# A change to a kernel

A Trainium2 kernel in raw Bass. Each change is traced through the code before it is run; then its result is given, and at the end why.

## The inputs

From the reference program:

~~~python
kernel_name = 'mk_gnn_resnorm_d4_gnn_r64_590b6a'
~~~

The reference program's inputs, by name, type and shape:

~~~text
x: float32 [50000, 256]
src: int32 [25000]
dst: int32 [25000]
edge_type_16: int32 [25000]
edge_type_24: int32 [25000]
edge_weight: float32 [25000]
L0_gnn_W: float32 [256, 512]
L0_gnn_gamma: float32 [256]
L0_gnn_beta: float32 [256]
L1_gnn_W1: float32 [16, 64, 4, 4]
L1_gnn_root1: float32 [256, 256]
L1_gnn_bias1: float32 [256]
L1_gnn_W2: float32 [16, 64, 4, 4]
L1_gnn_root2: float32 [256, 256]
L1_gnn_bias2: float32 [256]
L2_gnn_relation_emb: float32 [24, 256]
L2_gnn_fc_w: float32 [256, 512]
L2_gnn_fc_b: float32 [256]
L3_gnn_W1: float32 [256, 256]
L3_gnn_b1: float32 [256]
L3_gnn_W2: float32 [256, 256]
L3_gnn_b2: float32 [256]
~~~

## The kernel

This version passes the check below. Parts that the changes do not touch are left out, as marked.

~~~python
from contextlib import ExitStack
import numpy as np
import concourse.bass as bass
from concourse import mybir
F32 = mybir.dt.float32
BF16 = mybir.dt.bfloat16
F16 = mybir.dt.float16
I32 = mybir.dt.int32
ALU = mybir.AluOpType
ACT = mybir.ActivationFunctionType
AX = mybir.AxisListType
P = 128
# ... lines 13 to 15 left out
RING = 8
# ... lines 17 to 21 left out
ITEMS = ITEM_CHUNKS * P
R1, R2 = 16, 24
GROUP = 32
K3 = 3 * GROUP
EPS = 1e-5
FAR = 1 << 20
assert EP * EC == N_EDGES and max(R1, R2) < GROUP
OTHER, NODE, KIND, WEIGHT = range(4)
LOAD, STORE, LAST = range(3)
class Graph:
    def __init__(self, sb, name):
        self.meta = sb(f"{name}_meta", [P, ITEMS, 4], F32)
# ... lines 34 to 62 left out
def row_of(eng, graph, field, item):
    return eng.value_load(graph.table[0:1, field, bass.ds(item, 1)], min_val=0, max_val=ALL_ROWS - P)
def load_groups(eng, graph):
    return eng.value_load(graph.groups[0:1, 0:1], min_val=1, max_val=-(-MAX_ITEMS // RING))
def move_tiles(sp, graph, s, tiles, source, result, target, later=(), lead=0):
# ... lines 68 to 70 left out
    def rows_of(n, field, first_item):
        sp.load(regs[n], graph.table[0:1, field, bass.ds(first_item, RING)])
        return [sp.snap(r, min_val=0, max_val=ALL_ROWS - P) for r in regs[n]]
    def load(stream, row, slot, used=None):
# ... lines 75 to 77 left out
        sp.dma_start(buffer[:, slot, :], origin[bass.ds(row, P), :]).then_inc(loaded[slot], 16)
# ... lines 79 to 92 left out
    with sp.Fori(0, groups) as g:
        rows = rows_of("store", STORE, g * RING)
        next_rows = {n: rows_of(n, LOAD, (g + 1) * RING + n) for n in leads}
        for k in range(RING):
# ... lines 97 to 102 left out
            sp.dma_start(target[bass.ds(rows[k], P), :], result[:, k, :]).then_inc(s["stored"][k], 16)
# ... lines 104 to 112 left out
def gather_rows(pool, graph, s, index, gathered, source, extra=0, more=None):
# ... lines 114 to 122 left out
    def gather(item, slot):
        pool.tensor_copy(index[:, slot, :], graph.meta[:, bass.ds(item, 1), OTHER].bitcast(I32))\
# ... lines 125 to 127 left out
        pool.indirect_dma_start(gathered[:, slot, 0:D], None, source[0:N_NODES, :],
                                bass.IndirectOffsetOnAxis(ap=index[:, slot, :], axis=0),
# ... lines 130 to 169 left out
class Constants:
    def __init__(self, sb):
        self.iota16 = sb("iota16", [P, TILES + 1], F16)
# ... lines 173 to 184 left out
        self.before = sb("before", [P, P], BF16)
        self.not_before = sb("not_before", [P, P], BF16)
def make_constants(nc, c):
    with Phase(nc, "const") as ph:
        made, numbered, spared = ph.sem("made"), ph.sem("numbered"), ph.sem("spared")
        with nc.Block() as block:
            @block.vector
            def _(dve):
# ... lines 193 to 195 left out
                chain.step(dve.tensor_scalar(c.spare[:], c.spare_i[:], float(P), float(ROWS), ALU.mult, ALU.add))
            @block.gpsimd
            def _(pool):
                chain = Chain(pool, made)
                loose = dict(allow_small_or_imprecise_dtypes=True, channel_multiplier=0)
                pool.iota(c.iota16[:], [[1, TILES + 1]], 0, **loose)
                pool.iota(c.iota[:], [[1, TILES + 1]], 0, **loose)
                pool.iota(c.iota_kind[:], [[0, 3], [1, GROUP]], 0, **loose)
# ... lines 204 to 207 left out
                for t in (c.ident, c.ident_b, c.before, c.zeros_b, c.zero_row):
# ... lines 209 to 211 left out
                for t in (c.ident, c.ident_b):
                    chain.step(pool.affine_select(out=t[:], in_=t[:], compare_op=ALU.not_equal, fill=1.0, base=0,
                                                  pattern=[[-1, P]], channel_multiplier=1))
                chain.step(pool.affine_select(out=c.before[:], in_=c.before[:], compare_op=ALU.is_ge, fill=1.0,
# ... lines 216 to 218 left out
def sort_edges(nc, c, arrays, graphs, item_records):
    src, dst, kind16, kind24, weight = arrays
    HALF = RING // 2
    with Phase(nc, "sort") as ph:
# ... lines 223 to 247 left out
        with nc.Block() as block:
            @block.sync
            def _(sp):
# ... lines 251 to 254 left out
                for o in range(2):
                    sp.dma_start(item_records[o].rearrange("(p i) f -> p i f", p=P), graphs[o].meta[:])\
# ... lines 257 to 259 left out
            def _(dve):
# ... lines 261 to 263 left out
                for o in range(2):
# ... lines 265 to 268 left out
                    dve.tensor_copy(rec[:, o, :, NODE], local_i[:, o, :])
                dve.tensor_copy(rec[:, 1, :, KIND], raw[:, 2, :])
                dve.tensor_copy(rec[:, 0, :, KIND], raw[:, 3, :])
# ... lines 272 to 275 left out
                def make(column, k, sem):
                    for o in range(2):
                        a = dve.snap(column + o * (EC + 1)) if not isinstance(column, int) else column + o * (EC + 1)
                        dve.tensor_scalar(onehot[0:EP, o, k, :], c.iota16[0:EP, :], flat(bucket)[:, bass.ds(a, 1)], None,
                                          ALU.is_equal).then_inc(sem, 1)
                with dve.Fori(0, EC // RING) as g:
                    for k in range(RING):
                        dve.wait_ge(s_hist, (g * RING + k) * 2 + 2)
                        make(g * RING + k, k, s_hot)
                dve.wait_ge(s_hist, 2 * (EC + RING))
                for o in range(2):
                    b = graphs[o].buckets
                    chain.step(dve.tensor_scalar(b["int"][:], hist[o][:], float(P - 1), None, ALU.add))
                    chain.step(dve.tensor_single_scalar(b["int2"][:], b["int"][:], 7, op=ALU.logical_shift_right))
                    chain.step(dve.tensor_scalar(b["count"][:], b["int2"][:], 1.0, None, ALU.max))
                    chain.step(dve.tensor_tensor_scan(b["end"][:], c.ones_row[:], b["count"][:], 0.0, ALU.mult, ALU.add))
# ... lines 292 to 294 left out
                make(0, 0, s_hot2)
                with dve.Fori(0, EC // RING) as g:
                    for half in range(2):
                        step = g * 2 + half
                        for q in range(HALF):
                            k = half * HALF + q
                            column = g * RING + k
                            make(column + 1, (k + 1) % RING, s_hot2)
                            for o in range(2):
                                a = dve.snap(column + o * (EC + 1))
                                dve.wait_ge(s_rank, column * 2 + (o + 1))
                                dve.scalar_tensor_tensor(junk[0:EP, o, :], c.iota[0:EP, :], flat(bucket)[:, bass.ds(a, 1)],
                                                         rank[o][0:EP, :], ALU.is_equal, ALU.mult,
# ... lines 308 to 316 left out
                        dve.scalar_tensor_tensor(place[:, half], lane_i[:, half], float(ITEMS), item_i[:, half],
                                                 ALU.mult, ALU.add).then_inc(s_placed, 1)
            @block.scalar
            def _(act):
                act.wait_ge(s_rec, 1)
                with act.Fori(0, EC // RING) as g:
                    for half in range(2):
# ... lines 324 to 326 left out
                        act.copy(slot_rec[:, half], rec[:, :, bass.ds(column, HALF), :]).then_inc(s_staged, 1)
            @block.tensor
            def _(pe):
# ... lines 330 to 344 left out
                with pe.Fori(0, EC // RING) as g:
                    for k in range(RING):
                        column = g * RING + k
                        for o in range(2):
                            pe.wait_ge(s_hot2, column * 2 + (o + 1))
                            pe.matmul(rank[o][0:EP, :], c.before[0:EP, 0:EP], onehot[0:EP, o, k, :], start=False,
# ... lines 351 to 356 left out
            def _(pool):
                for g in graphs:
                    pool.memset(g.meta[:, :, KIND:], 0.0).then_inc(s_empty, 1)
                    pool.memset(g.meta[:, :, NODE], -1.0)
                    pool.memset(g.meta[:, :, OTHER].bitcast(I32), FAR).then_inc(s_empty, 1)
# ... lines 362 to 364 left out
                def scatter(step, half):
# ... lines 366 to 369 left out
                    for q in range(HALF):
                        for o in range(2):
                            pool.indirect_dma_start(item_records[o][:],
                                                    bass.IndirectOffsetOnAxis(ap=place[:, half, o, q:q + 1], axis=0),
                                                    slot_rec[:, half, o, q, :], None).then_inc(s_out[half], 16)
                def free(half, lap):
                    pool.wait_ge(s_out[half], lap * out_per_half)
# ... lines 377 to 386 left out
def make_items(nc, c, graphs, item_records, item_rows):
    with Phase(nc, "items") as ph:
# ... lines 389 to 399 left out
        with nc.Block() as block:
            @block.vector
            def _(dve):
                chain = Chain(dve, s_v)
                for o in range(2):
                    b = graphs[o].buckets
                    n = TILES
                    for q in range(ITEM_CHUNKS):
                        item = c.item_id[:, q:q + 1]
                        chain.step(dve.tensor_scalar(junk[:, 0:n], b["end"][:, 0:n], item, 0.0, ALU.is_le, ALU.add,
                                                     accum_out=tile_id[:, o, q:q + 1]))
                        for what, out in (("base", base), ("end", end)):
                            chain.step(dve.scalar_tensor_tensor(junk[:, 0:n], c.iota[:, 0:n], tile_id[:, o, q:q + 1],
                                                                b[what][:, 0:n], ALU.is_equal, ALU.mult,
# ... lines 414 to 416 left out
                    chain.step(dve.tensor_scalar(v[:, KEEP, :], tmp[:], 0.0, None, ALU.not_equal))
                    chain.step(dve.tensor_scalar(v[:, LOAD, :], tile_id[:, o, :], float(TILES - 1), float(P), ALU.min, ALU.mult))
                    chain.step(dve.tensor_scalar(v[:, LAST, :], end[:], -1.0, 0.0, ALU.add, ALU.max))
                    chain.step(dve.tensor_tensor(tmp[:], end[:], c.item_id[:], ALU.subtract))
                    chain.step(dve.tensor_scalar(tmp[:], tmp[:], 1.0, None, ALU.is_equal))
                    chain.step(dve.tensor_tensor(tmp2[:], v[:, LOAD, :], c.spare[:], ALU.subtract))
                    chain.step(dve.tensor_tensor(tmp2[:], tmp2[:], tmp[:], ALU.mult))
                    chain.step(dve.tensor_tensor(v[:, STORE, :], tmp2[:], c.spare[:], ALU.add))
                    chain.step(dve.tensor_copy(ints[:, o, :, :], v[:, 0:3, :]))
                    chain.step(dve.tensor_scalar(gi[:, o:o + 1], b["end"][:, n - 1:n], float(RING - 1), None, ALU.add))
# ... lines 427 to 430 left out
            def _(sp):
                for o in range(2):
                    sp.dma_start(graphs[o].meta[:], item_records[o].rearrange("(p i) f -> p i f", p=P)).then_inc(s_in, 16)
# ... lines 434 to 447 left out
def pass_wait(eng, s, sem, value):
    eng.wait_ge(sem, value)
    eng.sem_inc(s["passed"], 1)
def one_hot(dve, c, graph, out, item, weight, sem):
    dve.tensor_scalar(out, c.iota[:, 0:P], graph.meta[:, bass.ds(item, 1), NODE],
                      weight, ALU.is_equal, ALU.mult).then_inc(sem, 1)
class Pair:
    def __init__(self, group, n):
# ... lines 456 to 458 left out
        self.lap = group + n // PAIRS
        self.both = slice(self.slot, self.slot + 2)
    def each(self):
        return [(self.item + q, self.slot + q) for q in range(2)]
# ... lines 463 to 466 left out
def run_pairs(eng, graph, steps):
    groups = load_groups(eng, graph)
    for n in range(-max(ahead for _, ahead in steps), 0):
        for step, ahead in steps:
            if n + ahead >= 0:
                step(Pair(0, n + ahead))
    with eng.Fori(0, groups) as g:
        for n in range(PAIRS):
            for step, ahead in steps:
                step(Pair(g, n + ahead))
class Norm:
# ... lines 478 to 497 left out
    def invert(self, dve, pair):
# ... lines 499 to 504 left out
    def apply(self, act, s, pair, result, values, scale=None):
        pass_wait(act, s, self.shifted, pair.number + 1)
        for _, k in pair.each():
            act.wait_ge(s["stored"][k], (pair.lap + 1) * 16)
            act.activation(result[:, k, :], values[:, k, :], ACT.Identity,
                           scale=(self.scale if scale is None else scale)[:, k:k + 1], bias=self.bias[:, k:k + 1]).then_inc(s["out_ready"], 1)
def mean_layer(nc, c, graph, w, gamma, beta, eps, x_in, x_out):
    with Phase(nc, "l0") as ph:
# ... lines 513 to 521 left out
        for k in ("turned", "made", "a_done", "acc", "xt", "b_done", "products", "scaled", "shifted", "summed"):
            s[k] = ph.sem(k)
        inner, outer = Norm(ph, "inner", eps), Norm(ph, "outer", eps)
        with nc.Block() as block:
# ... lines 526 to 532 left out
            def _(dve):
                def make(pair):
                    for j, k in pair.each():
                        one_hot(dve, c, graph, hot[:, k, :], j, graph.meta[:, bass.ds(j, 1), WEIGHT], s["made"])
                def accumulate(pair):
                    for j, k in pair.each():
                        pass_wait(dve, s, s["a_done"], j + 1)
                        dve.wait_ge(s["acc"], j + 1)
                        dve.scalar_tensor_tensor(agg_t[:, k, :], agg_t[:, (k - 1) % RING, :],
                                                 graph.keep[:, bass.ds(j, 1)], ps_a[k % 2], ALU.mult, ALU.add)\
                            .then_inc(s["acc"], 1)
                        one_hot(dve, c, graph, hot[:, (k + 2) % RING, :], j + 2, graph.meta[:, bass.ds(j + 2, 1), WEIGHT],
                                s["made"])
# ... lines 546 to 548 left out
                def combine(pair):
                    for j, k in pair.each():
                        dve.scalar_tensor_tensor(scaled[:, k, :], products[:, k, :], inner.minus_mean[:, k:k + 1],
                                                 gamma[:], ALU.add, ALU.mult).then_inc(s["scaled"], 1)
                    pair.wait(dve, inner.scaled)
                    for j, k in pair.each():
                        dve.wait_ge(s["scaled"], j + 1)
                        dve.scalar_tensor_tensor(shifted[:, k, :], scaled[:, k, :], inner.scale[:, k:k + 1], beta[:],
                                                 ALU.mult, ALU.add).then_inc(s["shifted"], 1)
                    for j, k in pair.each():
                        dve.wait_ge(s["shifted"], j + 1)
                        dve.scalar_tensor_tensor(summed[:, k, :], shifted[:, k, :], 0.0, x[:, k, :], ALU.max, ALU.add,
# ... lines 561 to 568 left out
                make(Pair(0, 0))
                run_pairs(dve, graph, ((lambda p: inner.invert(dve, p), 1), (centre_inner, 2), (combine, 1),
                                       (lambda p: outer.invert(dve, p), 0), (lambda p: outer.shift(dve, p), 0),
# ... lines 572 to 587 left out
            def _(pe):
                def gather_sum(pair):
                    for j, k in pair.each():
                        pe.wait_ge(s["in_g"][k], (pair.lap + 1) * 16)
                        pe.wait_ge(s["made"], j + 1)
# ... lines 593 to 596 left out
                def turn(pair):
                    for j, k in pair.each():
                        pe.wait_ge(s["in_x"][k], (pair.lap + 1) * 16)
# ... lines 600 to 612 left out
def count_edges(nc, c, graph, node_rows):
    HALF = RING // 2
    with Phase(nc, "count") as ph:
        hot = ph.sb("hot", [P, RING, P], BF16)
        kind = ph.sb("kind", [P, RING, R1], BF16)
# ... lines 618 to 627 left out
        s = {k: ph.sem(k) for k in ("made", "counted", "taken", "zeroed", "passed", "turned", "named", "named_out",
                                    "summed", "hot_t", "kind2", "looked", "own", "shared", "chain", "last")}
        row_in = [ph.sem(f"row{h}") for h in range(2)]
        with nc.Block() as block:
            @block.sync
            def _(sp):
# ... lines 634 to 640 left out
                with sp.Fori(0, (groups + 1) // 2) as pair:
                    for h in range(2):
                        first = sp.snap((pair + 1) * 2 * RING + h * RING, min_val=0, max_val=ITEMS - RING)
                        sp.wait_ge(s["hot_t"], pair * 2 + (h + 1))
                        sp.dma_start(row[:, h], node_rows[bass.ds(first, RING), :].partition_broadcast(P))\
# ... lines 646 to 650 left out
            def _(dve):
                def kinds(out, item, n):
                    return dve.tensor_tensor(out, graph.meta[:, bass.ds(item, n), KIND].unsqueeze(2).broadcast_to([P, n, R1]),
                                             c.iota[:, 0:R1].unsqueeze(1).broadcast_to([P, n, R1]), ALU.is_equal)
                def make(item, half):
                    for q in range(HALF):
                        dve.tensor_scalar(hot[:, half * HALF + q, :], c.iota16[:, 0:P],
                                          graph.meta[:, bass.ds(item + q, 1), NODE], None, ALU.is_equal)
                    kinds(kind[:, half * HALF:(half + 1) * HALF, :], item, HALF).then_inc(s["made"], 1)
# ... lines 660 to 662 left out
                make(0, 0)
                make(HALF, 1)
                with dve.Fori(0, groups) as g:
                    for half in range(2):
                        pass_wait(dve, s, s["counted"], g * 2 + half + 1)
                        make((g + 1) * RING + half * HALF, half)
# ... lines 669 to 671 left out
                for r in range(R1):
                    last = dve.tensor_tensor_scan(total[:, r, :], graph.keep[:], window[:, r, :], 0.0, ALU.mult, ALU.add)
                last.then_inc(s["summed"], 1)
                def look(j, g, h, lap):
                    dve.wait_ge(row_in[h], (lap + 1) * 16)
                    dve.sem_inc(s["passed"], 1)
                    dve.tensor_scalar(hot_t[:, h], row[:, h], c.item_id[:, 0:1], None, ALU.is_equal).then_inc(s["hot_t"], 1)
                    kinds(kind2[:, h], j, RING).then_inc(s["kind2"], 1)
                def take(j, g, h):
# ... lines 681 to 683 left out
                    pass_wait(dve, s, s["own"], g + 1)
                    dve.tensor_reduce(graph.share[:, bass.ds(j, RING)], own[:, h], AX.X, ALU.add).then_inc(s["shared"], 1)
# ... lines 686 to 699 left out
            def _(act):
# ... lines 701 to 706 left out
                with act.Fori(0, groups) as g:
                    for half in range(2):
                        pass_wait(act, s, s["counted"], g * 2 + half + 1)
                        act.copy(window[:, :, bass.ds(g * RING + half * HALF, HALF)],
                                 ps_c[half].rearrange("p (k r) -> p r k", r=R1)).then_inc(s["taken"], 1)
            @block.tensor
            def _(pe):
                for q in range(ITEM_CHUNKS):
                    if q:
                        pe.wait_ge(s["named"], q)
                    pe.transpose(ps_n, graph.meta[:, q * P:(q + 1) * P, NODE], c.ident[:]).then_inc(s["turned"], 1)
                groups = load_groups(pe, graph)
                with pe.Fori(0, groups) as g:
                    for half in range(2):
                        pe.wait_ge(s["made"], g * 2 + half + 1)
                        pe.wait_ge(s["taken"], g * 2 + half + 1)
                        for q in range(HALF):
                            k = half * HALF + q
                            last = pe.matmul(ps_c[half][:, q * R1:(q + 1) * R1], hot[:, k, :], kind[:, k, :],
# ... lines 726 to 729 left out
                with pe.Fori(0, (groups + 1) // 2) as pair:
                    for h in range(2):
                        g = pair * 2 + h
                        pe.load(regs, graph.table[0:1, LAST, bass.ds(g * RING, RING)])
                        pass_wait(pe, s, s["hot_t"], g + 1)
                        for k in range(RING):
                            item = pe.snap(regs[k], min_val=0, max_val=ITEMS - 1)
                            last = pe.matmul(ps_e[h][:, k * R1:(k + 1) * R1], hot_t[:, h, k, :],
                                             total[:, :, bass.ds(item, 1)].rearrange("p r k -> p (r k)"), start=True, stop=True)
                        last.then_inc(s["looked"], 1)
def relation_layer(nc, c, graph, name, root, table, bias, eps, x_in, x_out, residual=None):
    with Phase(nc, name) as ph:
# ... lines 742 to 746 left out
        kind = ph.sb("kind", [P, RING, K3], BF16)
        first = ph.sb("first", [P, RING], F32)
# ... lines 749 to 760 left out
        with nc.Block() as block:
# ... lines 762 to 766 left out
            def _(pool):
                def add_bias(pair):
                    for j, k in pair.each():
                        pool.wait_ge(s["stored"][k], (pair.lap + 1) * 16)
                        pool.sem_inc(s["passed"], 1)
                        if residual is None:
                            pool.wait_ge(s["total"], j + 2)
                            pool.sem_inc(s["passed"], 1)
                            pool.tensor_tensor(biased[:, k, :], total[:, k, :], bias[:], ALU.add).then_inc(s["biased"], 1)
                        else:
                            pool.wait_ge(s["in_res"][k], (pair.lap + 1) * 16)
                            pool.sem_inc(s["passed"], 1)
                            pool.tensor_tensor(biased[:, k, :], res[:, k, :], bias[:], ALU.add).then_inc(s["res_done"], 1)
                gather_rows(pool, graph, s, index, gathered, x_in, more=(add_bias, 0 if residual is None else 3))
            @block.vector
            def _(dve):
                def make_kind(pair):
                    dve.tensor_scalar(first[:, pair.both], graph.keep[:, bass.ds(pair.item, 2)], -1.0, 1.0, ALU.mult, ALU.add)
                    for j, k in pair.each():
                        dve.tensor_scalar(kind[:, k, :], c.iota_kind[:], graph.meta[:, bass.ds(j, 1), KIND], None,
                                          ALU.is_equal).then_inc(s["made_kind"], 1)
                def make_hot(pair):
                    for j, k in pair.each():
                        one_hot(dve, c, graph, hot[:, k, :], j, graph.share[:, bass.ds(j, 1)], s["made_hot"])
                def multiply(pair):
                    if not isinstance(pair.number, int) or pair.number > 0:
                        pass_wait(dve, s, s["message"], pair.item)
                    for j, k in pair.each():
                        dve.wait_ge(s["in_g"][k], (pair.lap + 1) * 16)
# ... lines 796 to 800 left out
                def add_parts(pair):
                    for j, k in pair.each():
                        dve.wait_ge(s["multiplied"], j + 1)
                        dve.tensor_tensor(message[:, k % 4], part[:, k % 2, 0:2, :], part[:, k % 2, 2:4, :], ALU.add)\
                            .then_inc(s["message"], 1)
                def add_up(pair):
                    pass_wait(dve, s, s["b_done"], pair.number + 1)
                    for j, k in pair.each():
                        dve.wait_ge(s["total"], j + 1)
                        dve.scalar_tensor_tensor(total[:, k, :], total[:, (k - 1) % RING, :],
                                                 graph.keep[:, bass.ds(j, 1)], ps_b[k // 2 % 2][:, k % 2, :],
                                                 ALU.mult, ALU.add).then_inc(s["total"], 1)
                def add_residual(pair):
                    pass_wait(dve, s, s["res_done"], pair.item + 2)
                    for j, k in pair.each():
                        dve.wait_ge(s["total"], j + 2)
                        dve.scalar_tensor_tensor(summed[:, k, :], total[:, k, :], 1.0, biased[:, k, :], ALU.mult, ALU.add,
# ... lines 818 to 825 left out
                if residual is None:
                    run_pairs(dve, graph, ((add_up, 1), (multiply, 3), (make_hot, 3), (add_parts, 3), (make_kind, 6)))
                else:
                    run_pairs(dve, graph, ((add_up, 1), (multiply, 3), (add_residual, 1), (make_hot, 3), (add_parts, 3),
                                           (lambda p: norm.invert(dve, p), 0), (make_kind, 6),
                                           (lambda p: norm.shift(dve, p), 0), (centre, 1)))
            @block.scalar
            def _(act):
                def evacuate(pair):
# ... lines 835 to 837 left out
                    for j, k in pair.each():
                        act.activation(x_t[:, k, :], ps_x[:, k % 2, :], ACT.Copy, scale=first[:, k:k + 1])\
                            .then_inc(s["xt"], 1)
                def relu(pair):
                    for j, k in pair.each():
                        act.wait_ge(s["stored"][k], (pair.lap + 1) * 16)
# ... lines 844 to 851 left out
            def _(pe):
                def turn(pair):
                    if not isinstance(pair.number, int) or pair.number > 0:
                        pe.wait_ge(s["xt"], pair.item)
                    for j, k in pair.each():
                        pe.wait_ge(s["made_kind"], j + 1)
                        pe.transpose(ps_k[0:K3, k % 2 * P:(k % 2 + 1) * P], kind[:, k, :], c.ident_b[:])
                        pe.wait_ge(s["in_x"][k], (pair.lap + 1) * 16)
# ... lines 860 to 882 left out
def interaction_layer(nc, c, graph, w1, w2, bias, eps, x_in, x_out):
    with Phase(nc, "l3") as ph:
# ... lines 885 to 896 left out
        for k in ("made", "turned", "a_done", "acc", "xt", "mix", "b_done", "biased", "leaky", "squared", "rooted",
# ... lines 898 to 900 left out
        with nc.Block() as block:
# ... lines 902 to 908 left out
            def _(dve):
                def make(pair):
                    for j, k in pair.each():
                        one_hot(dve, c, graph, hot[:, k, :], j, graph.meta[:, bass.ds(j, 1), WEIGHT], s["made"])
                def accumulate(pair):
                    for j, k in pair.each():
                        pass_wait(dve, s, s["a_done"], j + 1)
                        dve.wait_ge(s["acc"], j + 1)
                        dve.scalar_tensor_tensor(agg_t[:, k, :], agg_t[:, (k - 1) % RING, :],
                                                 graph.keep[:, bass.ds(j, 1)], ps_a[k % 2], ALU.mult, ALU.add)\
                            .then_inc(s["acc"], 1)
                        one_hot(dve, c, graph, hot[:, (k + 2) % RING, :], j + 2, graph.meta[:, bass.ds(j + 2, 1), WEIGHT],
                                s["made"])
                def mix(pair):
                    pair.wait_items(dve, s["xt"])
                    for j, k in pair.each():
                        dve.wait_ge(s["acc"], j + 2)
                        dve.scalar_tensor_tensor(mix_t[:, k, :], x_t[:, k, :], 1.0, agg_t[:, k, :], ALU.add, ALU.mult)\
                            .then_inc(s["mix"], 1)
                def activate(pair):
                    for j, k in pair.each():
                        dve.wait_ge(s["b_done"], j + 1)
                        dve.tensor_tensor(biased[:, k, :], ps_b[k % 4], bias[:], ALU.add).then_inc(s["biased"], 1)
# ... lines 932 to 935 left out
                def guard(pair):
# ... lines 937 to 939 left out
                def invert(pair):
                    pair.wait(dve, s["guarded"])
                    dve.reciprocal(inverse[:, pair.both], guarded[:, pair.both]).then_inc(s["inverted"], 1)
                def add(pair):
                    pair.wait(dve, s["inverted"])
                    for j, k in pair.each():
                        dve.scalar_tensor_tensor(summed[:, k, :], leaky[:, k, :], inverse[:, k:k + 1], x[:, k, :],
                                                 ALU.mult, ALU.add, accum_out=norm.sum[:, k:k + 1]).then_inc(s["summed"], 1)
# ... lines 948 to 954 left out
                make(Pair(0, 0))
                run_pairs(dve, graph, ((guard, 1), (mix, 3), (invert, 1), (activate, 2), (add, 1),
                                       (lambda p: norm.invert(dve, p), 0), (lambda p: norm.shift(dve, p), 0),
                                       (accumulate, 5), (centre, 1)))
            @block.scalar
            def _(act):
# ... lines 961 to 964 left out
                def measure(pair):
# ... lines 966 to 971 left out
                run_pairs(act, graph, ((lambda p: norm.spread(act, p, summed), 0), (measure, 2), (evacuate, 4),
                                       (lambda p: norm.apply(act, s, p, result, summed), 0)))
            @block.tensor
            def _(pe):
                def gather_sum(pair):
                    for j, k in pair.each():
                        pe.wait_ge(s["in_g"][k], (pair.lap + 1) * 16)
                        pe.wait_ge(s["made"], j + 1)
# ... lines 980 to 983 left out
                def turn(pair):
                    for j, k in pair.each():
                        pe.wait_ge(s["in_x"][k], (pair.lap + 1) * 16)
# ... lines 987 to 1001 left out
MASK = -1e30
# ... lines 1003 to 1005 left out
class InverseRoot:
    def __init__(self, ph, name):
        self.v, self.log, self.y, self.a, self.b, self.root = (
            ph.sb(f"{name}_{k}", [P, RING], F32) for k in ("v", "log", "y", "a", "b", "root"))
        self.have_v, self.logged, self.first, self.s_a, self.s_b, self.done = (
            ph.sem(f"{name}_{k}") for k in ("have_v", "logged", "first", "s_a", "s_b", "done"))
    def guess(self, act, shift, pair):
# ... lines 1013 to 1015 left out
        act.activation(self.y[:, pair.both], self.log[:, pair.both], ACT.Exp, scale=-0.5, bias=shift[:])\
            .then_inc(self.first, 1)
    def square(self, dve, pair):
        pair.wait(dve, self.first)
        dve.tensor_tensor(self.a[:, pair.both], self.y[:, pair.both], self.y[:, pair.both], ALU.mult).then_inc(self.s_a, 1)
    def weigh(self, dve, pair):
        pair.wait(dve, self.s_a)
        dve.scalar_tensor_tensor(self.b[:, pair.both], self.a[:, pair.both], -0.5, self.v[:, pair.both], ALU.mult, ALU.mult)\
            .then_inc(self.s_b, 1)
    def improve(self, dve, pair):
        pair.wait(dve, self.s_b)
        dve.scalar_tensor_tensor(self.root[:, pair.both], self.b[:, pair.both], 1.5, self.y[:, pair.both], ALU.add, ALU.mult)\
            .then_inc(self.done, 1)
def attention_hop(nc, c, graph, name, head_w, tail_w, shift, x_in, x_out, residual=None):
    last_hop = residual is not None
    r = 2 if last_hop else 0
    Q = 4
    with Phase(nc, name) as ph:
        x, x_again, agg, y, result = (ph.sb(k, [P, RING, D], F32) for k in ("x", "x_again", "agg", "y", "result"))
        res, summed = (ph.sb(k, [P, RING, D], F32) for k in ("res", "summed")) if last_hop else (None, None)
        gathered = ph.sb("gathered", [P, RING, D + 1], F32)
        index = ph.sb("index", [P, RING, 1], I32)
        kind = ph.sb("kind", [P, RING, GROUP], F32)
        mask = ph.sb("mask", [P, RING, P], BF16)
        kind_t = ph.sb("kind_t", [GROUP, RING, P], F32)
        x_t = ph.sb("x_t", [P, Q, D], F32)
        head_t = ph.sb("head_t", [GROUP, Q, P], F32)
# ... lines 1043 to 1047 left out
        top, top_leaky, minus_max, scale_old, fresh, denom, guarded, inverse, total_sq, sums = (
            ph.sb(k, [P, RING], F32) for k in ("top", "top_leaky", "minus_max", "scale_old", "fresh", "denom", "guarded",
# ... lines 1050 to 1059 left out
        ps_g = ph.ps("g", [P, 2, D])
        s = ring_sems(ph, "turned", "agg_done", last_hop)
        for k in ("made", "turned", "evacuated", "projected", "ht", "tail", "diag", "e_done", "fifth", "minus", "top",
                  "leaky", "old", "mm", "expo", "t_done", "expo_t", "agg_done", "c1", "c2", "den", "agg", "guarded",
                  "inverted", "y", "squared", "summed"):
            s[k] = ph.sem(k)
        in_again = [ph.sem(f"in_again{k}") for k in range(RING)]
        inv = InverseRoot(ph, "inv")
        if last_hop:
            norm, inv2 = Norm(ph, "norm", None), InverseRoot(ph, "inv2")
        with nc.Block() as block:
            @block.sync
            def _(sp):
                later = [(x_again, x_in, in_again, s["y"], 0)]
                if last_hop:
                    later.append((res, residual, s["in_res"], s["summed"], 0))
                move_tiles(sp, graph, s, x, x_in, result, x_out, later, lead=8 + 2 * r)
            @block.gpsimd
            def _(pool):
# ... lines 1079 to 1090 stand in the diff
                        dve.wait_ge(s["in_g"][k], (pair.lap + 1) * 16)
                        dve.sem_inc(s["passed"], 1)
                        dve.tensor_tensor_reduce(out=junk[:, k % 2], in0=gathered[:, k, :], in1=ps_w[k % 2][:, 0:D + 1],
                                                 scale=1.0, scalar=0.0, op0=ALU.mult, op1=ALU.add,
                                                 accum_out=tail[:, k:k + 1]).then_inc(s["tail"], 1)
                def diagonal(pair):
                    for j, k in pair.each():
                        dve.wait_ge(s["tail"], j + 1)
                        dve.tensor_scalar(diag[:, k % Q, :], c.ident[:], tail[:, k:k + 1], None, ALU.mult)\
                            .then_inc(s["diag"], 1)
                def maximum(pair):
                    q = slice(pair.slot % Q, pair.slot % Q + 2)
                    scores = ps_e[pair.slot // 2 % 2][:, 0:2, :]
                    pair.wait(dve, s["fifth"])
                    dve.tensor_reduce(top[:, pair.both], scores, AX.X, ALU.max).then_inc(s["top"], 1)
                    dve.scalar_tensor_tensor(minus[:, q, 0:P], scores, -1.0, fifth[:, q, :], ALU.mult, ALU.min)\
                        .then_inc(s["minus"], 1)
                    pair.wait(dve, s["top"])
                    dve.scalar_tensor_tensor(top_leaky[:, pair.both], top[:, pair.both], 0.2, top[:, pair.both], ALU.mult,
                                             ALU.max).then_inc(s["leaky"], 1)
                def old_maximum(j, k):
                    pass_wait(dve, s, s["mm"], j + 1)
                    dve.scalar_tensor_tensor(minus[:, k % Q, P:P + 1], minus_max[:, (k - 1) % RING:(k - 1) % RING + 1],
                                             graph.keep[:, bass.ds(j, 1)], restart[:, bass.ds(j, 1)], ALU.mult, ALU.add)\
                        .then_inc(s["old"], 1)
                def new_maximum(pair, j, k):
                    pass_wait(dve, s, s["leaky"], pair.number + 1)
                    dve.wait_ge(s["old"], j + 1)
                    dve.scalar_tensor_tensor(minus_max[:, k:k + 1], top_leaky[:, k:k + 1], -1.0, minus[:, k % Q, P:P + 1],
                                             ALU.mult, ALU.min).then_inc(s["mm"], 1)
                def rescale(pair):
                    corr = expo[:, pair.both, P]
                    pair.wait_items(dve, s["expo"])
# ... lines 1124 to 1139 stand in the diff
                        .then_inc(s["guarded"], 1)
                def invert(pair):
                    pair.wait(dve, s["guarded"])
                    dve.reciprocal(inverse[:, pair.both], guarded[:, pair.both]).then_inc(s["inverted"], 1)
# ... lines 1144 to 1150 stand in the diff
                def have_square(pair):
                    pair.wait_items(dve, s["squared"])
                    dve.tensor_scalar(inv.v[:, pair.both], total_sq[:, pair.both], TINY, None, ALU.max).then_inc(inv.have_v, 1)
                def add_residual(pair):
                    pass_wait(dve, s, inv.done, pair.number + 1)
                    for j, k in pair.each():
                        dve.wait_ge(s["in_res"][k], (pair.lap + 1) * 16)
                        dve.scalar_tensor_tensor(summed[:, k, :], y[:, k, :], inv.root[:, k:k + 1], res[:, k, :],
                                                 ALU.mult, ALU.add, accum_out=norm.sum[:, k:k + 1]).then_inc(s["summed"], 1)
                def centre(pair):
                    pair.wait_items(dve, s["summed"])
                    norm.centre(dve, pair)
                def have_variance(pair):
                    pair.wait_items(dve, norm.squared)
                    dve.tensor_scalar(inv2.v[:, pair.both], norm.squares[:, pair.both], 1.0 / D, EPS, ALU.mult, ALU.add)\
                        .then_inc(inv2.have_v, 1)
                def shift_bias(pair):
                    pair.wait(dve, inv2.done)
                    dve.tensor_tensor(norm.bias[:, pair.both], norm.minus_mean[:, pair.both], inv2.root[:, pair.both],
                                      ALU.mult).then_inc(norm.shifted, 1)
                for buffer in (agg, denom, minus_max):
                    dve.memset(buffer[:], 0.0)
                dve.tensor_scalar(restart[:], graph.keep[:], FLOOR, -FLOOR, ALU.mult, ALU.add).then_inc(s["zeroed"], 1)
                dve.memset(result[:], 0.0).then_inc(s["zeroed"], 1)
                dve.wait_ge(s["zeroed"], 2)
                dve.sem_inc(s["mm"], 1)
                dve.sem_inc(s["agg"], 1)
                first, second = (lambda pair: pair.each()[0]), (lambda pair: pair.each()[1])
# ... lines 1179 to 1194 stand in the diff
                def exponentials(pair):
                    for j, k in pair.each():
                        act.wait_ge(s["mm"], j + 2)
                        act.activation(expo[:, k, :], minus[:, k % Q, :], ACT.Exp, scale=-1.0,
                                       bias=minus_max[:, k:k + 1], accum_out=sums[:, k:k + 1]).then_inc(s["expo"], 1)
                def leak(pair):
                    q = slice(pair.slot % Q, pair.slot % Q + 2)
                    pair.wait(act, s["e_done"])
                    act.activation(fifth[:, q, :], ps_e[pair.slot // 2 % 2][:, 0:2, :], ACT.Copy, scale=-0.2)\
                        .then_inc(s["fifth"], 1)
                def measure(pair):
                    for j, k in pair.each():
                        act.wait_ge(s["y"], j + 1)
                        act.activation(squares[:, k % 2, :], y[:, k, :], ACT.Square, accum_out=total_sq[:, k:k + 1])\
                            .then_inc(s["squared"], 1)
                def turned_exponentials(pair):
                    q = slice(pair.slot % Q, pair.slot % Q + 2)
                    pair.wait(act, s["t_done"])
                    act.copy(expo_t[:, q, :], ps_t[:, 0:2, :]).then_inc(s["expo_t"], 1)
                def heads(pair):
                    q = slice(pair.slot % Q, pair.slot % Q + 2)
                    pair.wait(act, s["projected"])
                    act.copy(head_t[0:R2, q, :], ps_kh[0:R2, 1]).then_inc(s["ht"], 1)
                def evacuate(pair):
                    q = slice(pair.slot % Q, pair.slot % Q + 2)
                    pair.wait_items(act, s["turned"])
                    act.copy(x_t[:, q, :], ps_x[:])
                    act.copy(kind_t[:, pair.both, :], ps_kh[0:GROUP, 0]).then_inc(s["evacuated"], 1)
                def scale_rows(pair):
                    pass_wait(act, s, inv.done, pair.number + 1)
                    for _, k in pair.each():
                        act.wait_ge(s["stored"][k], (pair.lap + 1) * 16)
# ... lines 1227 to 1238 stand in the diff
                def turn(pair):
                    dynamic = not isinstance(pair.number, int)
                    if dynamic or pair.number > 0:
                        pe.wait_ge(s["evacuated"], pair.number)
                    if dynamic or pair.number > 1:
                        pe.wait_ge(s["ht"], pair.number - 1)
                    for j, k in pair.each():
                        pe.wait_ge(s["made"], j + 1)
                        pe.transpose(ps_kh[0:GROUP, 0, k % 2, :], kind[:, k, :], c.ident[:])
                        pe.wait_ge(s["in_x"][k], (pair.lap + 1) * 16)
                        for f in range(2):
                            last = pe.transpose(ps_x[:, k % 2, f * P:(f + 1) * P], x[:, k, f * P:(f + 1) * P], c.ident[:])
                        last.then_inc(s["turned"], 1)
                def project(pair):
                    q = slice(pair.slot % Q, pair.slot % Q + 2)
# ... lines 1254 to 1263 left out
                def scores(pair):
                    pair.wait(pe, s["ht"])
                    for j, k in pair.each():
                        out = ps_e[k // 2 % 2][:, k % 2, :]
                        pe.matmul(out, mask[:, k, :], c.ident_b[:], start=True, stop=False)
# ... lines 1269 to 1277 left out
                def aggregate(pair):
                    pair.wait(pe, s["expo_t"])
                    pe.wait_ge(s["agg"], pair.item + 1)
                    for j, k in pair.each():
                        pe.wait_ge(s["in_g"][k], (pair.lap + 1) * 16)
                        pe.matmul(ps_g[:, k % 2, :], expo_t[:, k % Q, :], gathered[:, k, 0:D], start=True, stop=True)\
# ... lines 1284 to 1286 left out
class Weights:
    def __init__(self, sb):
# ... lines 1289 to 1293 left out
        self.head = sb("head_w", [P, 2, GROUP], F32)
        self.tail = sb("tail_w", [GROUP, D + 1], F32)
# ... lines 1296 to 1299 left out
def load_weights(nc, c, w, a):
    with Phase(nc, "weights") as ph:
# ... lines 1302 to 1310 left out
        with nc.Block() as block:
            @block.sync
            def _(sp):
# ... lines 1314 to 1334 left out
                for k in range(2):
                    for part in range(3):
                        sp.dma_start(full[k][part * GROUP:part * GROUP + R1, :], a[f"L1_gnn_W{k + 1}"]).then_inc(s_in, 16)
# ... lines 1338 to 1341 left out
            def _(dve):
# ... lines 1343 to 1348 left out
                for k in range(2):
                    source = full[k]
                    for part in range(3):
                        rows = slice(part * GROUP, (part + 1) * GROUP)
# ... lines 1353 to 1356 left out
                chain.step(dve.tensor_tensor(w.l3_bias[:], w.l3_bias[:], bias2[:], ALU.add))
                dve.wait_ge(s_fc, 1)
                for f in range(2):
                    chain.step(dve.tensor_copy(w.head[:, f, 0:R2], ps_h[:, f * GROUP:f * GROUP + R2]))
                chain.step(dve.tensor_copy(w.tail[0:R2, :], ps_t[0:R2, 0:D + 1]))
            @block.tensor
            def _(pe):
                pe.wait_ge(s_in, 20 * 16)
                for f in range(2):
                    for b in range(2):
                        pe.matmul(ps_h[:, f * GROUP:f * GROUP + R2], fc[:, b, f * P:(f + 1) * P], rel[:, b, :],
# ... lines 1368 to 1411 left out
def kernel(**inputs):
# ... lines 1413 to 1416 left out
    aps = {k[3:]: nc.dram_tensor(k, v.shape, mybir.dt.from_np(v.dtype), kind="ExternalInput").ap()
           for k, v in arrays.items()}
    out = nc.dram_tensor("out", (ALL_ROWS, D), F32, kind="ExternalOutput").ap()
# ... lines 1420 to 1422 left out
~~~

## The check

Each version is built for the chip and then run in the instruction-level simulator with its race detector on. The run must end, and the outputs must be finite and agree with the reference within bounds. A version can fail by a data race, a semaphore race, a deadlock, NaN or inf, wrong values, a read of memory that it has not written, or a refusal by the build. The simulator fills memory that was never written with NaN and refuses most reads of bytes that still belong to an earlier tile.

## Change 1, to the kernel above

~~~diff
--- before.py
+++ after.py
@@ -1079,12 +1079,11 @@
                 gather_rows(pool, graph, s, index, gathered, x_in, extra=2 * r + 2)
             @block.vector
             def _(dve):
-                def make(pair):
-                    for j, k in pair.each():
-                        dve.tensor_scalar(kind[:, k, :], c.iota16[:, 0:GROUP], graph.meta[:, bass.ds(j, 1), KIND], None,
-                                          ALU.is_equal)
-                        dve.tensor_scalar(mask[:, k, :], c.iota16[:, 0:P], graph.meta[:, bass.ds(j, 1), NODE], MASK,
-                                          ALU.not_equal, ALU.mult).then_inc(s["made"], 1)
+                def make(j, k):
+                    dve.tensor_scalar(kind[:, k, :], c.iota16[:, 0:GROUP], graph.meta[:, bass.ds(j, 1), KIND], None,
+                                      ALU.is_equal)
+                    dve.tensor_scalar(mask[:, k, :], c.iota16[:, 0:P], graph.meta[:, bass.ds(j, 1), NODE], MASK,
+                                      ALU.not_equal, ALU.mult).then_inc(s["made"], 1)
                 def score(pair):
                     pass_wait(dve, s, s["projected"], pair.number + 1)
                     for j, k in pair.each():
@@ -1124,16 +1123,18 @@
                     dve.tensor_tensor(scale_old[:, pair.both], corr, graph.keep[:, bass.ds(pair.item, 2)], ALU.mult)\
                         .then_inc(s["c1"], 1)
                     dve.tensor_tensor(fresh[:, pair.both], sums[:, pair.both], corr, ALU.subtract).then_inc(s["c2"], 1)
-                def add_up(pair):
+                def ready_to_add(pair):
                     pass_wait(dve, s, s["c2"], pair.number + 1)
                     pass_wait(dve, s, s["agg_done"], pair.item + 2)
                     for j, k in pair.each():
-                        before = (k - 1) % RING
-                        pass_wait(dve, s, s["agg"], j + 1)
-                        dve.scalar_tensor_tensor(denom[:, k:k + 1], denom[:, before:before + 1], scale_old[:, k:k + 1],
-                                                 fresh[:, k:k + 1], ALU.mult, ALU.add).then_inc(s["den"], 1)
-                        dve.scalar_tensor_tensor(agg[:, k, :], agg[:, before, :], scale_old[:, k:k + 1],
-                                                 ps_g[:, k % 2, :], ALU.mult, ALU.add).then_inc(s["agg"], 1)
+                        pass_wait(dve, s, in_again[k], (pair.lap + 1) * 16)
+                def add_up(j, k):
+                    before = (k - 1) % RING
+                    pass_wait(dve, s, s["agg"], j + 1)
+                    dve.scalar_tensor_tensor(denom[:, k:k + 1], denom[:, before:before + 1], scale_old[:, k:k + 1],
+                                             fresh[:, k:k + 1], ALU.mult, ALU.add).then_inc(s["den"], 1)
+                    dve.scalar_tensor_tensor(agg[:, k, :], agg[:, before, :], scale_old[:, k:k + 1],
+                                             ps_g[:, k % 2, :], ALU.mult, ALU.add).then_inc(s["agg"], 1)
                 def guard(pair):
                     pair.wait_items(dve, s["den"])
                     dve.tensor_scalar(guarded[:, pair.both], denom[:, pair.both], 1e-30, None, ALU.max)\
@@ -1144,7 +1145,6 @@
                 def add_self(pair):
                     pass_wait(dve, s, s["inverted"], pair.number + 1)
                     for j, k in pair.each():
-                        pass_wait(dve, s, in_again[k], (pair.lap + 1) * 16)
                         dve.wait_ge(s["agg"], j + 2)
                         dve.scalar_tensor_tensor(y[:, k, :], agg[:, k, :], inverse[:, k:k + 1], x_again[:, k, :], ALU.mult,
                                                  ALU.add).then_inc(s["y"], 1)
@@ -1179,16 +1179,18 @@
                 steps = [(lambda p: inv2.square(dve, p), 0)] if last_hop else []
                 steps += [(lambda p: inv.square(dve, p), r), (rescale, r + 2)]
                 steps += [(lambda p: inv2.weigh(dve, p), 0)] if last_hop else []
-                steps += [(lambda p: inv.weigh(dve, p), r), (maximum, r + 4), (lambda p: old_maximum(*first(p)), r + 4)]
+                steps += [(lambda p: inv.weigh(dve, p), r), (score, r + 5)]
                 steps += [(lambda p: inv2.improve(dve, p), 0)] if last_hop else []
-                steps += [(lambda p: inv.improve(dve, p), r), (score, r + 5), (lambda p: new_maximum(p, *first(p)), r + 4),
-                          (diagonal, r + 5), (lambda p: old_maximum(*second(p)), r + 4)]
+                steps += [(lambda p: inv.improve(dve, p), r), (diagonal, r + 5)]
                 steps += [(shift_bias, 0), (add_residual, r)] if last_hop else []
-                steps += [(have_square, r + 1), (lambda p: new_maximum(p, *second(p)), r + 4)]
-                steps += [(have_variance, r - 1)] if last_hop else []
-                steps += [(make, r + 8), (add_up, r + 2), (guard, r + 2)]
+                steps += [(have_square, r + 1)] + ([(have_variance, r - 1)] if last_hop else [])
+                steps += [(ready_to_add, r + 2), (lambda p: add_up(*first(p)), r + 2), (maximum, r + 4),
+                          (lambda p: add_up(*second(p)), r + 2), (lambda p: make(*first(p)), r + 8), (guard, r + 2),
+                          (lambda p: make(*second(p)), r + 8), (invert, r + 2),
+                          (lambda p: old_maximum(*first(p)), r + 4), (add_self, r + 2),
+                          (lambda p: new_maximum(p, *first(p)), r + 4)]
                 steps += [(centre, r)] if last_hop else []
-                steps += [(invert, r + 2), (add_self, r + 2)]
+                steps += [(lambda p: old_maximum(*second(p)), r + 4), (lambda p: new_maximum(p, *second(p)), r + 4)]
                 run_pairs(dve, graph, steps)
             @block.scalar
             def _(act):
@@ -1227,12 +1229,13 @@
                         act.activation(result[:, k, :], y[:, k, :], ACT.Copy, scale=inv.root[:, k:k + 1])\
                             .then_inc(s["out_ready"], 1)
                 act.preload_act_table_set("natural_log_exp_and_others")
-                steps = [(exponentials, r + 3), (leak, r + 4), (measure, r + 1)]
+                steps = [(leak, r + 4), (measure, r + 1)]
                 steps += [(lambda p: norm.square(act, p, summed), r - 1)] if last_hop else []
                 steps += [(turned_exponentials, r + 3), (lambda p: inv.guess(act, shift, p), r + 1)]
                 steps += [(lambda p: inv2.guess(act, shift, p), r - 1)] if last_hop else []
                 steps += [(heads, r + 6), (evacuate, r + 7)]
                 steps += [(lambda p: norm.apply(act, s, p, result, summed, inv2.root), 0)] if last_hop else [(scale_rows, 0)]
+                steps += [(exponentials, r + 4)]
                 run_pairs(act, graph, steps)
             @block.tensor
             def _(pe):
~~~

### Trace

1. Hunks in order.
 - DVE `make` becomes per item `(j, k)`. It writes `kind`, `mask` and increments `made`.
 - `add_up` splits into `ready_to_add(pair)` (waits c2, agg_done, and now `in_again[k]`) and `add_up(j, k)`, on `denom`, `agg`, `ps_g`, sems `den` and `agg`.
 - `add_self` loses the `in_again[k]` wait in front of its read of `x_again`.
 - The DVE step list is reordered: score and diagonal go early, then ready_to_add and add_up interleaved with maximum and make. The old/new maximum steps go last.
 - ACT: `exponentials` moves from first at lead r+3 to last at r+4. It touches `minus`, `minus_max`, `expo`, `sums`, sem `expo`.

2. ACT order, r=0, trip n. The old stream is ..., scale_rows(n-1), exponentials(n+3), leak(n+4). In the new one trip n-1 ends with exponentials(n-1+4) = exponentials(n+3), then leak(n+4) starts trip n. The stream is the same. In the prologue, pair 0 falls at the end of n=-4 instead of the start of n=-3, between the same neighbours. The only difference is one extra pair after the last trip. With groups=1 that is pair 7 at n=3, waiting `mm` ≥ j+2 for items 14 and 15, so 17. DVE starts `mm` at 1 and makes new_maximum at r+4, so it has produced 16 items: 17. The wait is met.

3. Does the extra exponentials leave bytes in conflict? It reads `minus` slots 2 and 3 and writes `expo` slots 6 and 7. Those slots last served pair 3, which rescale read long before. Pair 3's `expo` was also read by PE before its agg_done, which DVE awaited in ready_to_add(3) at n=1. `mm` of pair 7 follows on the same DVE stream. Closed.

4. `minus` has Q=4 slots, so pairs p and p+2 share them. maximum(n+4) writes over minus(n+2), read by exponentials(n+2). At n=0, pair 4 uses slots 0,1, last used by pair 2. `rescale` at r+2 waits `pair.wait_items(dve, s["expo"])` for pair 2 and is second in the trip, ahead of maximum. old_maximum writes column P later still. Closed.

5. `mask` and `kind` have 8 slots, so make(n+8) writes over pair n+4. PE reads `mask[:, k, :]` in scores(n+4). Does DVE know that this read is over? maximum(n+4) waits `fifth`, leak waits `e_done` of that pair, and maximum stands before both make steps in the new list. The kind transpose precedes projection and hence scores. Had make stood ahead of maximum this would be open; it does not. Closed.

6. The split accumulate. `first(p)` and `second(p)` return (j, k), defined above the list; the arities of add_up, make and old_maximum match. Pair 0: `agg` starts at 1. Item 0 waits agg ≥ 1 and raises it to 2; item 1 waits ≥ 2. add_up second reads `agg[:, before]` after that wait. Its `denom` read needs the previous denom, issued before the previous agg whose increment is awaited; VectorE's queue is strict FIFO in the Trainium skill's page on the TensorE. guard waits `den` by items after both. invert waits guarded; add_self waits inverted and agg ≥ j+2. Closed.

7. `ps_g` between the two add_ups: maximum now runs there. PE's next aggregate waits `pe.wait_ge(s["agg"], pair.item + 1)`. For pair 1 that is 3, reached only after item 1's add has finished reading. So no PE write meets the second read of the bank. maximum reads `ps_e`, another buffer, and ACT's read of the same scores ended before `fifth`. Closed.

8. `x_again`: ready_to_add waits `in_again[k]` at (lap+1)*16 for both slots on DVE, before add_self of the same pair on the same engine. The count of waits per slot and lap is unchanged. The next load of a slot is gated by `s["y"]`, which comes after add_self, so the semaphore cannot advance beneath the wait. The read stays ordered.

9. Can the earlier wait on `in_again` close a cycle? Last hop, r=2, trip n: it concerns pair n+4. If SP issues that load around item position n, after the store of result(n), it needs out_ready(n). norm.apply(n) needs `shifted` from shift_bias(n), which stands before ready_to_add. ACT work ahead of apply in the trip, `turned_exponentials` apart, is:
 - leak(n+6), fed by diagonal(n+6) in trip n-1;
 - measure(n+3), fed by add_self(n+3) in trip n-1;
 - norm.square(n+1), fed by centre(n+1) in trip n-1;
 - inv.guess(n+3), fed by have_square(r+1), placed before ready_to_add;
 - inv2.guess(n+1), fed by have_variance(r-1), also before it;
 - heads(n+8), whose projection needs at most tail(n+7) from score(r+5), now earlier;
 - evacuate(n+9), needing made(n+9), from make in trip n-1.
 None needs a DVE step placed after ready_to_add in trip n. `y(n)` and `summed(n)` are old. No cycle follows.

10. agg_done in ready_to_add(n+r+2), now ahead of maximum. PE's aggregate needs expo_t of that pair, from turned_exponentials at r+3 one trip earlier, and `agg` for the preceding pair, also one trip earlier. PE work that could queue ahead of it: scores at r+5 in the previous trip needs diag(r+5) of that trip; the exponential transposes at r+3 need expo from the end of the previous ACT trip, fed by mm in DVE's previous trip. If turn had lead r+8 and stood ahead of aggregate it would wait on a make now behind ready_to_add. The PE step list is left out; turn's wait on `evacuated` ≥ pair.number beside evacuate at r+7 agrees with lead r+7. This stays the only residual doubt.

11. maximum chain. maximum(n+4) waits fifth from leak, first in ACT's trip; leak needs nothing late in DVE's trip. old first waits mm of the preceding item, from the previous trip. new first waits leaky and old; old second waits that mm; new second follows. `minus_max[:, k-1]` is thus complete each time. exponentials waits mm j+2, whose instruction waited leaky, issued after the 0:P write of `minus`. Closed.

12. score early: in_g for pair n+5 (slots of pair n+1) needs only agg_done(n+1), from an earlier trip. `tail` and `diag` reuse: diagonal(n+5) writes over diag(n+3), whose scores ended before maximum(n+3) in trip n-1. `top`, `top_leaky`, `scale_old` and `fresh` have eight slots each and their readers are trips behind. Closed.

13. Last-hop statistics: add_residual(r) waits inv.done after improve(r) in the same trip, and centre(r) follows it; have_variance(r-1) waits squares of a pair centred one trip before. The order holds.

14. Weighing: no operand changes engine, memory or shape, and no buffer grows. The riskiest accesses are the new `mask` write at r+8, closed by `pair.wait(dve, s["fifth"])` in maximum ahead of it, and the earlier `in_again` wait, closed by shift_bias, have_square and have_variance standing ahead of ready_to_add. The unprinted PE order leaves a small chance of deadlock. The forecast is that the version passes.

Verdict before the run: it passes the check (chance of passing: 88 in 100).

### Result

The version passed the check.

## Why change 1 passed

A near version failed with a data race:

~~~text
RaceCondition: Single-core race (core 0)
WRITE(l2a_mask) without proper synchronization with prior op READ(l2a_mask) which is PE instruction #12428, but this WRITE is only synchronized with PE instructions through #12427.
Prior Instruction I-8356 :  PE Matmult wait:S[l2a_ht]>=1 out=[dt.float32@l2a_ps_e0_set:[[512, 128], [1, 128]]] in=[dt.bfloat16@ident_b_set:[[128, 128], [1, 128]], dt.bfloat16@l2a_mask_set:[[1024, 128], [1, 128]]] start_tensor_calc=True stop_tensor_calc=False tile_size=(128, 128) tile_position=(0, 0) 
[cut]
~~~

From that version to this one:

~~~diff
--- before.py
+++ after.py
@@ -1185,7 +1185,8 @@
                 steps += [(shift_bias, 0), (add_residual, r)] if last_hop else []
                 steps += [(have_square, r + 1)] + ([(have_variance, r - 1)] if last_hop else [])
-                steps += [(ready_to_add, r + 2), (lambda p: add_up(*first(p)), r + 2), (lambda p: make(*first(p)), r + 8),
-                          (lambda p: add_up(*second(p)), r + 2), (lambda p: make(*second(p)), r + 8), (guard, r + 2),
-                          (maximum, r + 4), (invert, r + 2), (lambda p: old_maximum(*first(p)), r + 4), (add_self, r + 2),
+                steps += [(ready_to_add, r + 2), (lambda p: add_up(*first(p)), r + 2), (maximum, r + 4),
+                          (lambda p: add_up(*second(p)), r + 2), (lambda p: make(*first(p)), r + 8), (guard, r + 2),
+                          (lambda p: make(*second(p)), r + 8), (invert, r + 2),
+                          (lambda p: old_maximum(*first(p)), r + 4), (add_self, r + 2),
                           (lambda p: new_maximum(p, *first(p)), r + 4)]
                 steps += [(centre, r)] if last_hop else []
~~~

The place most easily broken is the `mask` ring. It has `RING` = 8 slots and `make` runs at lead r+8, so `make` for pair n+r+8 overwrites the slots of pair n+r+4. PE reads those slots in `scores` with `pe.matmul(out, mask[:, k, :], c.ident_b[:], start=True, stop=False)`.

A printed DVE wait that covers that matmul in the same trip is `pair.wait(dve, s["fifth"])` in `maximum`, also at r+4. ACT's `leak` raises `fifth` after `pair.wait(act, s["e_done"])`, so the scores of that pair are finished. In this version `(maximum, r + 4)` stands ahead of both `make` steps.

The near version had both `make` steps before `maximum`. Its message names exactly this pair: a WRITE of `l2a_mask` against a PE Matmult reading `l2a_mask` into `l2a_ps_e0`, with DVE synchronized only through PE instruction #12427 while the read is #12428. The message shows that the waits that stood earlier reach PE's stream one instruction short of the mask read. It does not name them. The read waits `S[l2a_ht]>=1`, which points to pair 0 in the prologue, where `ready_to_add` has not run yet, so the last of them is likely `projected` in `score`. Moving `maximum` up supplies the missing one.

The deciding rule, that a write needs a wait covering the earlier read by another engine, comes from the message; the skill's overview also says engines synchronize only through semaphores.

The trace in hindsight. The forecast was right. Step 5 decided it: it named the slot distance, PE's mask read and `maximum` before `make`, and said the opposite order would be open, which the near version's run confirms. 

Step 9 rested on a guess about where SP issues the `in_again` load, since the body of `move_tiles` is left out. Step 10 inferred the lead of PE's `turn`, because the PE step list is left out. Step 8's claim that `s["y"]` gates the next load rests partly on the same unprinted body. The pass settles the deadlock doubts of steps 9 and 10 for the checked inputs in the simulator; it settles nothing about a chip.

To carry over. When steps of a software-pipelined engine stream are reordered, check for each ring write that a wait covering the other engine's last read of the slots it overwrites still comes earlier in that stream.
